# A change to a kernel

A Trainium2 kernel in raw Bass. Each change is traced through the code before it is run; then its result is given, and at the end why.

## The inputs

The reference program's inputs, by name, type and shape:

~~~text
x: float32 [64, 32, 128]
cond_1024: float32 [64, 128]
L0_cond_Wx: float32 [128, 128]
L0_cond_Wh: float32 [128, 128]
L0_cond_b: float32 [128]
L0_ffn_ws1: float32 [128, 128]
L0_ffn_bs1: float32 [128]
L0_ffn_ws2: float32 [128, 128]
L0_ffn_bs2: float32 [128]
L0_ffn_We1: float32 [31, 128, 128]
L0_ffn_Be1: float32 [31, 128]
L0_ffn_We2: float32 [31, 128, 128]
L0_ffn_Be2: float32 [31, 128]
L0_ffn_Wr: float32 [128, 31]
L0_ffn_br: float32 [31]
L1_cond_gate_w: float32 [384, 4]
L1_cond_gate_b: float32 [4]
L1_cond_time_w: float32 [128, 8]
L1_cond_time_b: float32 [8]
L1_cond_ew1: float32 [4, 128, 512]
L1_cond_eb1: float32 [4, 512]
L1_cond_ew2: float32 [4, 512, 128]
L1_cond_eb2: float32 [4, 128]
L1_cond_sw1: float32 [128, 512]
L1_cond_sb1: float32 [512]
L1_cond_sw2: float32 [512, 128]
L1_cond_sb2: float32 [128]
L1_ffn_gate_w: float32 [8, 128]
L1_ffn_w1: float32 [8, 128, 512]
L1_ffn_b1: float32 [8, 512]
L1_ffn_w2: float32 [8, 512, 128]
L1_ffn_b2: float32 [8, 128]
~~~

## The kernel

This version passes the check below. Parts that the changes do not touch are left out, as marked.

~~~python
from contextlib import ExitStack
import concourse.bass as bass
from concourse import mybir
ACT = mybir.ActivationFunctionType
ALU = mybir.AluOpType
AX = mybir.AxisListType.X
F32 = mybir.dt.float32
F32R = mybir.dt.float32r
BF16 = mybir.dt.bfloat16
I32 = mybir.dt.int32
U32 = mybir.dt.uint32
B, T, D = 64, 32, 128
NT = B * T
P = 128
TILES = NT // P
C0 = 512
J0 = NT // C0
C1 = 1024
E0, K0 = 31, 3
N0 = E0 + 1
EC, KC = 4, 2
NC_ = EC + 1
EF, KF = 8, 2
FC = 4
H = FC * P
GW = 32
# ... lines 27 to 30 left out
R_BC = R_B0 + N0
R_BF = R_BC + NC_ * FC
R_YC = R_BF + EF * FC
# ... lines 34 to 36 left out
SQ = 3
T0 = 4 * SQ
N_TOK0 = T0 * P
TR = 256
STR0 = N_TOK0 + TR
M0 = N_TOK0 // TR - 1
DYN0 = (N_TOK0 * K0 - K0) // TR
# ... lines 44 to 49 stand in the diff
N_A = J0 + NA
LAG0 = 3
# ... lines 52 to 58 stand in the diff
    return (0, SQ)[u] if u < 2 else (u + 1) % 2
def columns(e, q):
    a, b = q * C0, (q + 1) * C0
# ... lines 62 to 91 left out
STATIC = EF
# ... lines 93 to 98 left out
KB = 1024
WR = 4
def build(nc, x, cond, Wx, Wh, rb, ws1, bs1, ws2, bs2, We1, Be1, We2, Be2, Wr, br,
          cgw, cgb, ctw, ctb, ew1, eb1, ew2, eb2, sw1, sb1, sw2, sb2, fgw, fw1, fb1, fw2, fb2, out):
    ctx = ExitStack()
    with ctx:
        TOP = 207 * KB
        base = (nc.sbuf_base + 63) // 64 * 64
        ctx.enter_context(nc.sbuf_tensor("arena", [P, TOP // 4], F32))
        def at(name, offset, shape, dt):
            return nc.alloc_sbuf_tensor_at(name, shape, dt, offset=base + offset)
# ... lines 110 to 119 left out
        def sem(name):
            return ctx.enter_context(nc.semaphore(name))
        x_f = at("x_f", 0, [P, NT], F32)
        xrow_a = at("xrow_a", 96 * KB, [P, XR, 2, ROW], F32)
        xrow_b = at("xrow_b", 8 * KB, [P, NTAU - XR, 2, ROW], F32)
        h_f = at("h_f", 8 * KB, [P, NT], F32)
        c_f = at("c_f", 8 * KB, [P, NT], F32)
        w1d = at("w1d", 74 * KB, [P, 2, 2, H], F32R)
        in_hi = at("in_hi", 16 * KB, [P, NT], F32R)
        in_lo = at("in_lo", 24 * KB, [P, NT], F32R)
        hid2h = at("hid2h", 16 * KB, [P, FC, TS], F32R)
# ... lines 131 to 138 stand in the diff
        rawf_b = at("rawf_b", 84 * KB, [P, 2, H], F32)
        yg = at("yg", 109 * KB, [P, 2, C0], F32)
        g0a = at("g0a", 64 * KB, [P, 2, NG0, C0], F32)
        g0c = at("g0c", 8 * KB, [P, 2, 2, C0], F32)
        wc1 = at("wc1", 64 * KB, [P, NC_, 2, H], F32R)
        wc2 = at("wc2", 84 * KB, [P, NC_, 2, H], F32R)
        rawc1 = at("rawc1", 64 * KB, [P, NC_, 2, H], F32)
        rawc2 = at("rawc2", 84 * KB, [P, NC_, 2, H], F32)
# ... lines 147 to 154 stand in the diff
        hid_lo = at("hid_lo", 138 * KB, [P, RING, C0], F32R)
        wf1 = at("wf1", 150 * KB, [P, EF, 2, H], F32R)
        gates_T = at("gates_T", 167 * KB, [GW, NT], F32)
        stage0 = at("stage0", 84 * KB, [P, T0, D], F32)
        xr_a = at("xr_a", 16 * KB, [P, XR0 // 2, 2, D], F32)
# ... lines 160 to 169 stand in the diff
        bsb = at("bsb", 85 * KB, [P, 2, 2, D], F32)
        o2 = at("o2", 88 * KB, [P, TILES, D], F32)
        obias = at("obias", 88 * KB, [P, TILES, D], F32)
# ... lines 173 to 176 left out
        R0 = 90 * KB
# ... lines 178 to 180 left out
        taken = at("taken", R0 + 6 * KB, [P, TILES, GW], BF16)
# ... lines 182 to 184 left out
        take8 = at("take8", R0 + 12 * KB + 512, [P, TILES, 8], F32)
        ssum = at("ssum", R0 + 13 * KB, [P, TILES], F32)
        rsum = at("rsum", R0 + 13 * KB + 64, [P, TILES], F32)
# ... lines 188 to 194 stand in the diff
        cols = sb("cols", [P, ROWS], F32)
        ident = sb("ident", [P, P], F32)
        wx = sb("wx", [D, D], F32)
# ... lines 198 to 229 left out
        slot0 = sb("slot0", [P, T0, E0], F32)
        tops = sb("tops", [P, T0, 8], F32)
        idxy = sb("idxy", [P, T0, K0], I32)
        y_first = sb("y_first", [P, E0], F32)
        y_later = sb("y_later", [P, E0], F32)
        idx0 = sb("idx0", [P, T0, K0], I32)
        g3 = sb("g3", [P, T0, K0], F32)
        kk0 = sb("kk0", [P, M0], F32)
        base0 = sb("base0", [P, E0], F32)
        run0 = sb("run0", [P, E0], F32)
        u_cnt = sb("u_cnt", [P, E0], F32)
        u_m = sb("u_m", [P, E0], F32)
        u_end = sb("u_end", [P, E0], F32)
        u_e = sb("u_e", [1, DYN0], F32)
        u_off = sb("u_off", [1, DYN0], F32)
        u_real = sb("u_real", [1, DYN0], F32)
        tab0 = sb("tab0", [1, 2, DYN0], I32)
# ... lines 247 to 265 left out
        cf = sb("cf", [P, 32], F32)
# ... lines 267 to 281 left out
        ps = ctx.enter_context(nc.psum_tensor("ps", [P, 8, 512], F32))
        bank = lambda n: ps[:, n, :]
# ... lines 284 to 296 left out
        s_w0 = sem("s_w0")
        s_w0b = sem("s_w0b")
        s_wc = sem("s_wc")
        s_wc2 = sem("s_wc2")
        s_b2 = sem("s_b2")
        s_gd = sem("s_gd")
# ... lines 303 to 317 left out
        s_const = sem("s_const")
# ... lines 319 to 331 left out
        s_h = sem("s_h")
        s_inhi = sem("s_inhi")
        s_inlo = sem("s_inlo")
        s_res = sem("s_res")
# ... lines 336 to 339 left out
        s_gates = sem("s_gates")
# ... lines 341 to 354 stand in the diff
        s_sum0 = sem("s_sum0")
        s_back = sem("s_back")
# ... lines 357 to 364 stand in the diff
        s_x1lo = sem("s_x1lo")
        s_wcl = sem("s_wcl")
# ... lines 367 to 400 left out
        s_tab = sem("s_tab")
        s_tr = sem("s_tr")
        s_xhi = sem("s_xhi")
        s_xlo = sem("s_xlo")
        s_m1 = sem("s_m1")
# ... lines 406 to 417 left out
        def xr0(t):
            k = t % XR0
# ... lines 420 to 430 stand in the diff
            return nc.values_load_multi_w_load_instructions(
# ... lines 432 to 440 left out
        def added(eng, t):
            eng.wait_ge(s_sa[t % 2], 16 * 4 * K0 + 32 * (t // 2 + 1))
        def xrow(t):
            return xrow_a[:, t, :, :] if t < XR else xrow_b[:, t - XR, :, :]
        def merge(eng, parts):
            added(eng, NTAU - 1)
            for k in parts:
                eng.dma_start(o1[:, 4 * k:4 * k + 4, :], out_p[:, 4 * k:4 * k + 4, :]).then_inc(s_yst[k], 16)
            for k in parts:
                eng.wait_ge(s_sum, k + 1)
# ... lines 451 to 464 left out
        def _(sp):
# ... lines 466 to 485 left out
            assert len(small) == N_SMALL
# ... lines 487 to 500 stand in the diff
            past = multi(tabf[0:1, :], mybir.EngineType.SP, E0 * STR0)
            def fill(e):
                sp.dma_start(rows0(xd[bass.ds(past[e], TR), :]), zero0[:]).then_inc(s_fill, 16)
# ... lines 504 to 514 left out
            sp.dma_start(gt_d, gates_T[:, SQ * C0:NT]).then_inc(s_gd, 16)
            sp.wait_ge(s_gd, 16)
# ... lines 517 to 621 left out
        def _(pool):
# ... lines 623 to 631 left out
            def link(ins):
                made[0] += 1
                ins.then_inc(s_pk, 1)
                pool.wait_ge(s_pk, made[0])
# ... lines 636 to 647 left out
            link(G.tensor_scalar(base0[:], cf[:, 0:E0], float(STR0), 1.0, ALU.mult, ALU.add))
            link(G.tensor_copy(run0[:], base0[:]))
            link(G.memset(empty9[:], 0.0))
# ... lines 651 to 661 stand in the diff
                for i in range(4 * q, 4 * q + 4):
                    for k in range(K0):
                        G.indirect_dma_start(
# ... lines 665 to 722 stand in the diff
            for i in range(T0):
                for k in range(K0):
                    G.indirect_dma_start(
                        out=ygat[:, i, k, :], out_offset=None, in_=yd,
                        in_offset=bass.IndirectOffsetOnAxis(ap=idxy[:, i, k:k + 1].bitcast(U32), axis=0),
                        bounds_check=NT0 * TR - 1, oob_is_err=False).then_inc(s_gath[i // 4], 16)
            pool.wait_ge(s_back, SQ)
# ... lines 730 to 780 left out
        def _(act):
            A = nc.scalar
            act.dma_start(wx[:], Wx).then_inc(s_rnnw, 16)
            act.dma_start(rb_c[:], rb.unsqueeze(1)).then_inc(s_rnnw, 16)
# ... lines 785 to 789 left out
            def in_high(q):
# ... lines 791 to 804 stand in the diff
                A.activation(h_f[:, t * B:(t + 1) * B], ps[:, t % 2, 0:B], ACT.Tanh,
                             bias=rb_c[:, 0:1]).then_inc(s_h, 1)
# ... lines 807 to 816 stand in the diff
            def item0(n):
                e, q = DENSE[n]
# ... lines 819 to 859 stand in the diff
                else:
# ... lines 861 to 874 stand in the diff
                act.wait_ge(s_x1, SQ + k + 1)
                A.activation(in_hi[:, cut], x_f[:, cut], ACT.Copy).then_inc(s_x1hi, 1)
            x1_hi(0)
            x1_hi(1)
            def tokens_out(g):
                i, n, _ = GROUPS[g]
                act.wait_ge(s_ctp, g + 1)
                A.activation(stage[:, i:i + n, 0:D], bank(3)[:, 0:n * D].rearrange("p (i d) -> p i d", d=D),
                             ACT.Copy).then_inc(s_ctk, 1)
            for u in range(NU):
                e, q, lo, hi = UNITS[u]
                for f in range(FC):
                    n = FC * u + f
                    src = bank(4 + n % 4)[:, lo:hi]
                    bias = cols[:, R_BC + e * FC + f:R_BC + e * FC + f + 1]
# ... lines 890 to 895 left out
                    if not cast_by_vector(u, f):
                        if n >= RING:
                            act.wait_ge(s_y, n - RING + 1)
                        A.activation(hid_hi[:, n % RING, lo:hi], src, ACT.Gelu_apprx_tanh,
                                     bias=bias).then_inc(s_hia, 1)
# ... lines 901 to 979 left out
        def _(dve):
            chain = [0]
            def link(ins):
                chain[0] += 1
                ins.then_inc(s_v, 1)
                dve.wait_ge(s_v, chain[0])
# ... lines 986 to 1049 left out
            def stage_out(q):
                dve.wait_ge(s_htp, q + 1)
                V.tensor_copy(stage0[:, 4 * q:4 * q + 4, :].rearrange("p i d -> p (i d)"),
                              bank(4 + q % 2)).then_inc(s_st0, 1)
            def places0(q):
# ... lines 1055 to 1061 left out
                for i in range(4 * q, 4 * q + 4):
                    V.max(tops[:, i, :], slot0[:, i, :]).then_inc(s_v, 1)
                    chain[0] += 1
                dve.wait_ge(s_v, chain[0])
                V.tensor_scalar(idx0[:, cut, :], tops[:, cut, 0:K0], -1.0, None, ALU.add).then_inc(s_idx, 1)
                V.tensor_tensor(run0[:], run0[:], ranks[:, 4, :], ALU.add).then_inc(s_run, 1)
# ... lines 1068 to 1097 stand in the diff
                dve.wait_ge(s_v, chain[0])
                V.tensor_scalar(idxy[:], tops[:, :, 0:K0], -1.0, None, ALU.add).then_inc(s_idx, 1)
            def gates3(q):
                cut = slice(4 * q, 4 * q + 4)
                link(V.tensor_tensor(which[:], sloty[:, cut, :].unsqueeze(2).broadcast_to([P, 4, K0, E0]),
                                     tops[:, cut, 0:K0].unsqueeze(3).broadcast_to([P, 4, K0, E0]), ALU.is_equal))
                link(V.tensor_tensor(which[:], which[:], gates[:, cut, 0:E0].unsqueeze(2).broadcast_to([P, 4, K0, E0]),
                                     ALU.mult))
# ... lines 1106 to 1116 stand in the diff
                route0(q, 0)
                if q < SQ:
# ... lines 1119 to 1125 left out
                if q == 1:
                    biases_and_modulation()
# ... lines 1128 to 1133 stand in the diff
                k = n - J0
                if n < N_A:
                    dve.wait_ge(s_g0a[k // NG0 % 2], 16 * (k // NG0 // 2 + 1))
# ... lines 1137 to 1154 stand in the diff
                dve.wait_ge(s_gath[q], 16 * (4 * K0 + (T0 * K0 if q == 2 else 0)))
                for k in range(K0):
                    for i in tiles:
                        if k == 0:
                            op = V.tensor_scalar(ygat[:, i, 0, :], ygat[:, i, 0, :], g3[:, i, 0:1], None, ALU.mult)
                        else:
                            op = V.scalar_tensor_tensor(ygat[:, i, 0, :], ygat[:, i, k, :], g3[:, i, k:k + 1],
                                                        ygat[:, i, 0, :], ALU.mult, ALU.add)
                        if k < K0 - 1:
                            op.then_inc(s_v, 1)
                            chain[0] += 1
                        else:
# ... lines 1167 to 1195 stand in the diff
                    dve.wait_ge(s_yst[t % 4], 16 * (t // 4))
# ... lines 1197 to 1220 stand in the diff
                dve.wait_ge(s_res, 4)
                if q < SQ:
                    dve.wait_ge(s_back, q + 1)
                else:
                    dve.wait_ge(s_y0, N_ITEMS0)
                V.tensor_tensor(x_f[:, cut], x_f[:, cut], bank(q), ALU.add).then_inc(s_x1, 1)
            def x1_lo(k):
# ... lines 1228 to 1230 left out
                V.tensor_tensor(in_lo[:, cut], x_f[:, cut], in_hi[:, cut].bitcast(F32), ALU.subtract).then_inc(s_x1lo, 1)
# ... lines 1232 to 1428 left out
            dve.wait_ge(s_tab, 5)
            _, expert_of = nc.values_load_multi_w_load_instructions(
# ... lines 1431 to 1437 stand in the diff
                dve.wait_ge(s_exf, t + 1)
# ... lines 1439 to 1447 left out
                V.tensor_tensor(g_f[:, t % 4, :].unsqueeze(2), exf[:, t % 4, :, e], rsum_f[:].unsqueeze(2),
                                ALU.mult).then_inc(s_g, 1)
# ... lines 1450 to 1484 left out
        def _(pe):
            M = nc.tensor
            def mm3(o, wts, src, start=True, stop=True):
                (wa, wb), (va, vb) = wts, src
                M.matmul(o, wa, va, start=start, stop=False, skip_group_check=True)
                M.matmul(o, wa, vb, start=False, stop=False, skip_group_check=True)
                return M.matmul(o, wb, va, start=False, stop=stop, skip_group_check=True)
# ... lines 1492 to 1517 left out
            def gates_turn(q, k):
# ... lines 1519 to 1534 left out
            def ranks0(q):
# ... lines 1536 to 1540 left out
                M.matmul(to[:, 0:4, :], below[:], taken[:, 4 * q:4 * q + 4, 0:E0], start=True, stop=False,
                         skip_group_check=True)
                for i in range(4):
                    op = M.matmul(to[:, i + 1:5, :], ones_b[:],
                                  taken[:, 4 * q + i:4 * q + i + 1, 0:E0].broadcast_to([P, 4 - i, E0]),
                                  start=False, stop=i == 3, skip_group_check=True)
                op.then_inc(s_rk, 1)
            between = {t: [] for t in range(T + 1)}
# ... lines 1549 to 1555 stand in the diff
                between[i // 2].append((x_tile, i))
# ... lines 1557 to 1563 stand in the diff
                    pe.wait_ge(s_cond, 1)
                    prev = cond2[:, 0, :]
                else:
                    pe.wait_ge(s_h, t)
# ... lines 1568 to 1574 stand in the diff
                    work[0](*work[1:])
                if t == 18:
                    pe.wait_ge(s_small, 16 * N_SMALL)
                    M.transpose(ps[:, 6, 128:128 + ROWS], rows[:], ident[0:ROWS, 0:ROWS]).then_inc(s_rowp, 1)
# ... lines 1579 to 1582 left out
            pe.wait_ge(s_h, T)
            logits(3, 3)
            for work in between[T]:
                work[0](*work[1:])
# ... lines 1587 to 1607 stand in the diff
                    pe.wait_ge(s_lg, 4)
                M.matmul(bank(j), be2[:], gates_T[:, j * C0:(j + 1) * C0], start=True, stop=False,
                         skip_group_check=True)
# ... lines 1611 to 1619 left out
            def turn0(t):
                pe.wait_ge(s_ld[t % XR0], 16 * (t // XR0 + 1))
                if t >= 2:
                    pe.wait_ge(s_xlo, t - 1)
# ... lines 1624 to 1626 left out
                op.then_inc(s_tr, 1)
            def first0(t):
                pe.wait_ge(s_xlo, t + 1)
# ... lines 1630 to 1661 stand in the diff
                turn0(t)
            for n in range(N_A - LAG0, N_A):
                second0(n)
            pe.wait_ge(s_tab, 3)
            expert_of0 = multi(tab0[0:1, 1, :], mybir.EngineType.PE, E0)
# ... lines 1667 to 1673 left out
            def back(q):
                pe.wait_ge(s_sum0, 4 * q + 4)
                if q < 2:
                    pe.wait_ge(s_yo, NT0 - 1 + q)
# ... lines 1678 to 1854 left out
def kernel(**inputs):
# ... lines 1856 to 1861 left out
    for name in _INS:
        a = _np.ascontiguousarray(inputs[name])
        arrays[f"in_{name}_dram"] = a
        args.append(nc.dram_tensor(f"in_{name}_dram", a.shape, _mybir.dt.from_np(a.dtype), kind="ExternalInput").ap())
    args.append(nc.dram_tensor("out_0_dram", (B, T, D), F32, kind="ExternalOutput").ap())
# ... lines 1867 to 1869 left out
~~~

## The check

Each version is built for the chip and then run in the instruction-level simulator with its race detector on. The run must end, and the outputs must be finite and agree with the reference within bounds. A version can fail by a data race, a semaphore race, a deadlock, NaN or inf, wrong values, a read of memory that it has not written, or a refusal by the build. The simulator fills memory that was never written with NaN and refuses most reads of bytes that still belong to an earlier tile.

## Change 1, to the kernel above

~~~diff
--- before.py
+++ after.py
@@ -44,6 +44,7 @@
 NT0 = E0 + DYN0
 ROWS0 = E0 * STR0 + TR
 XR0 = 12
+WC_AT = list(range(8, 28, 4)) + list(range(32, 47, 3))
 DENSE = [(0, q) for q in range(J0)] + [(e, SQ) for e in range(1, N0)]
 N_ITEMS0 = len(DENSE)
 NA = 15
@@ -52,7 +53,6 @@
 NG0 = 5
 ORDER = [0, SQ] + list(range(1, SQ))
 N_BLK = N0 // 4
-VB = 4
 Q1 = NT // C0
 SEEN = {0: (0, NT), 1: (0, NT), 2: None, 3: (T_HEAD * B, NT), 4: (0, NT)}
 def y_bank(u):
@@ -131,8 +131,7 @@
         hid2l = at("hid2l", 20 * KB, [P, FC, TS], F32R)
         xs_hl = at("xs_hl", 24 * KB, [P, 3, 2, TS], F32R)
         w1 = at("w1", 32 * KB, [P, 2, N0, D], F32R)
-        w2 = at("w2", 135 * KB, [P, 2, N0, D], F32R)
-        raw1 = at("raw1", 48 * KB, [P, N0, D], F32)
+        raw1 = at("raw1", 135 * KB, [P, N0, D], F32)
         raw2 = at("raw2", 151 * KB, [P, N0, D], F32)
         wf2 = at("wf2", 32 * KB, [P, EF, FC, 2, P], F32R)
         rawf_a = at("rawf_a", 64 * KB, [P, 2, H], F32)
@@ -147,8 +146,6 @@
         b2diag = at("b2diag", 0, [P, TILES, D], F32)
         xtok = at("xtok", 114 * KB, [P, 2, 4, D], F32)
         hid0 = at("hid0", 109 * KB, [P, 3, C0], F32)
-        hid_hi0 = at("hid_hi0", 115 * KB, [P, 4, C0], F32R)
-        hid_lo0 = at("hid_lo0", 123 * KB, [P, 3, C0], F32R)
         yg0 = at("yg0", 129 * KB, [P, 3, C0], F32)
         hid = at("hid", 118 * KB, [P, 4, C0], F32)
         hid_hi = at("hid_hi", 126 * KB, [P, RING, C0], F32R)
@@ -160,10 +157,8 @@
         xr_b = at("xr_b", 24 * KB, [P, XR0 // 2, 2, D], F32)
         yr = at("yr", 167 * KB, [P, 4, 2, D], F32)
         hr = at("hr", 171 * KB, [P, 3, TR], F32)
-        xs0 = at("xs0", 175 * KB, [P, 3, 2, TR], F32R)
-        hr_hi = at("hr_hi", 181 * KB, [P, 3, TR], F32R)
-        hr_lo = at("hr_lo", 184 * KB, [P, 3, TR], F32R)
-        w1d0 = at("w1d0", 187 * KB, [P, 2, 2, D], F32R)
+        xs0 = at("xs0", 175 * KB, [P, 3, TR], F32)
+        w1d0 = at("w1d0", 187 * KB, [P, 2, D], F32)
         zero0 = at("zero0", 189 * KB, [P, 2, D], F32)
         ygat = at("ygat", 168 * KB, [P, T0, K0, D], F32)
         ysb = at("ysb", 82 * KB, [P, 3, 2, D], F32)
@@ -188,7 +183,7 @@
         u_cmp = at("u_cmp", R0 + 2 * KB, [P, E0, E0], F32)
         u_past = at("u_past", R0 + 7 * KB, [1, DYN0, E0], F32)
         u_pm = at("u_pm", R0 + 9 * KB + 512, [1, DYN0, E0], F32)
-        sloty = at("sloty", R0 + 7 * KB, [P, T0, E0], F32)
+        sloty = at("sloty", R0 + 12 * KB, [P, T0, E0], F32)
         later = at("later", R0 + 9 * KB + 512, [P, T0, E0], F32)
         which = at("which", R0 + 2 * KB, [P, 4, K0, E0], F32)
         rows = sb("rows", [ROWS, P], F32)
@@ -341,14 +336,13 @@
         s_gTp = sem("s_gTp")
         s_gT = sem("s_gT")
         s_v = sem("s_v")
-        s_whi = [sem(f"s_whi{k}") for k in range(2)]
-        s_wlv = [sem(f"s_wlv{k}") for k in range(2)]
-        s_wlp = [sem(f"s_wlp{k}") for k in range(2)]
+        s_whi = sem("s_whi")
+        s_wlo = sem("s_wlo")
+        s_wch = sem("s_wch")
         s_htp = sem("s_htp")
         s_st0 = sem("s_st0")
         s_w1d0 = sem("s_w1dz")
         s_thi = sem("s_thi")
-        s_tlo = sem("s_tlo")
         s_ty = sem("s_ty")
         s_yo = sem("s_yo")
         s_g3 = sem("s_g3")
@@ -357,8 +351,6 @@
         s_z0 = sem("s_z0")
         s_hid0 = sem("s_hid0")
         s_hg0 = sem("s_hg0")
-        s_hi0 = sem("s_hi0")
-        s_lo0 = sem("s_lo0")
         s_y0 = sem("s_y0")
         s_x1 = sem("s_x1")
         s_x1hi = sem("s_x1hi")
@@ -420,11 +412,6 @@
             return (xr_a, xr_b)[k // (XR0 // 2)][:, k % (XR0 // 2), :, :]
         def z_bank(n):
             return 4 + (n if n < N_A else n - N_A) % 4
-        def low_of(eng, layer, e):
-            if e // 4 < VB:
-                eng.wait_ge(s_wlv[layer], e // 4 + 1)
-            else:
-                eng.wait_ge(s_wlp[layer], e // 4 - VB + 1)
         def rows0(r):
             return r.rearrange("(p a) d -> p a d", a=2)
         def multi(row, engine, most):
@@ -487,14 +474,10 @@
             for dst, src in small:
                 sp.dma_start(dst, src).then_inc(s_small, 16)
             half = N0 // 2
-            for first, raw, routed, shared in ((True, raw1, We1, ws1), (True, raw2, We2, ws2),
-                                               (False, raw1, We1, ws1), (False, raw2, We2, ws2)):
-                if first:
-                    sp.dma_start(raw[:, 0, :], shared).then_inc(s_w0, 16)
-                    sp.dma_start(raw[:, 1:half, :], routed[0:half - 1].rearrange("e k f -> k e f")).then_inc(s_w0, 16)
-                else:
-                    sp.dma_start(raw[:, half:N0, :],
-                                 routed[half - 1:E0].rearrange("e k f -> k e f")).then_inc(s_w0b, 16)
+            for raw, routed, shared, landed in ((raw1, We1, ws1, s_w0), (raw2, We2, ws2, s_w0b)):
+                sp.dma_start(raw[:, 0, :], shared).then_inc(landed, 16)
+                sp.dma_start(raw[:, 1:half, :], routed[0:half - 1].rearrange("e k f -> k e f")).then_inc(landed, 16)
+                sp.dma_start(raw[:, half:N0, :], routed[half - 1:E0].rearrange("e k f -> k e f")).then_inc(landed, 16)
             sp.wait_ge(s_away, 2)
             sp.dma_start(rows0(xd[E0 * STR0:ROWS0, :]), zero0[:]).then_inc(s_fill, 16)
             sp.wait_ge(s_tab, 1)
@@ -651,11 +634,6 @@
             G.memset(empty9[:, :, D:D + 1].bitcast(I32), AWAY).then_inc(s_away, 1)
             pool.wait_ge(s_xp, TILES)
             G.memset(zero0[:], 0.0).then_inc(s_away, 1)
-            def in_low(q):
-                cut = slice(q * C0, (q + 1) * C0)
-                pool.wait_ge(s_inhi, q + 1)
-                G.tensor_tensor(in_lo[:, cut], h_f[:, cut], in_hi[:, cut].bitcast(F32),
-                                ALU.subtract).then_inc(s_inlo, 1)
             def scatter0(q):
                 pool.wait_ge(s_idx, q + 1)
                 pool.wait_ge(s_st0, q + 1)
@@ -665,58 +643,29 @@
                             out=xd, out_offset=bass.IndirectOffsetOnAxis(ap=idx0[:, i, k:k + 1].bitcast(U32), axis=0),
                             in_=stage0[:, i, :], in_offset=None, bounds_check=ROWS0 - 1, oob_is_err=False
                         ).then_inc(s_disp, 16)
-            in_low(0)
-            scatter0(0)
-            in_low(1)
-            in_low(2)
-            scatter0(1)
-            in_low(3)
-            scatter0(2)
-            for b in range(VB, N_BLK):
-                for layer, (w, raw) in enumerate(((w1, raw1), (w2, raw2))):
-                    pool.wait_ge(s_whi[layer], b + 1)
-                    cut = slice(4 * b, 4 * b + 4)
-                    G.tensor_tensor(w[:, 1, cut, :], raw[:, cut, :], w[:, 0, cut, :].bitcast(F32),
-                                    ALU.subtract).then_inc(s_wlp[layer], 1)
-            for q in range(4):
+            def residual(q):
                 cut = slice(q * C0, (q + 1) * C0)
-                pool.wait_ge(*((s_x1, q + 1) if q < SQ else (s_h, T)))
                 G.tensor_tensor(x_f[:, cut], x_f[:, cut], h_f[:, cut], ALU.add).then_inc(s_res, 1)
-            def split_c(w, raws, e):
-                raw = raws[:, e, 1, :]
-                link(G.tensor_copy(w[:, e, 0, :], raw))
-                G.tensor_tensor(w[:, e, 1, :], raw, w[:, e, 0, :].bitcast(F32), ALU.subtract).then_inc(s_wcl, 1)
-            pool.wait_ge(s_tab, 3)
-            shape = [P, T0, E0]
-            link(G.tensor_tensor(y_later[:], u_end[:], u_m[:], ALU.subtract))
-            link(G.tensor_tensor(y_later[:], y_later[:], cf[:, 0:E0], ALU.subtract))
-            link(G.tensor_scalar(y_later[:], y_later[:], float(TR), float(TR * (E0 - 1)), ALU.mult, ALU.add))
-            link(G.tensor_scalar(y_first[:], cf[:, 0:E0], float(TR), 1.0, ALU.mult, ALU.add))
-            link(G.tensor_tensor(sloty[:], slot0[:], base0[:].unsqueeze(1).broadcast_to(shape), ALU.subtract))
-            link(G.tensor_scalar(later[:], sloty[:], float(TR), None, ALU.is_ge))
-            link(G.tensor_tensor(later[:], later[:], y_later[:].unsqueeze(1).broadcast_to(shape), ALU.mult))
-            link(G.tensor_tensor(sloty[:], sloty[:], later[:], ALU.add))
-            link(G.tensor_tensor(sloty[:], sloty[:], y_first[:].unsqueeze(1).broadcast_to(shape), ALU.add))
-            G.tensor_tensor(sloty[:], sloty[:], taken[:, 0:T0, 0:E0], ALU.mult).then_inc(s_const, 1)
-            pool.wait_ge(s_wc, 32)
-            for e in range(NC_):
-                split_c(wc1, rawc1, e)
-            pool.wait_ge(s_wc2, 16 * NC_)
+            pool.wait_ge(s_h, 9)
+            residual(0)
+            for q in range(SQ):
+                scatter0(q)
+            for q in range(1, 4):
+                if q < SQ:
+                    pool.wait_ge(s_x1, q + 1)
+                residual(q)
             pool.wait_ge(s_tab, 3)
             expert_of0 = multi(tab0[0:1, 1, :], mybir.EngineType.Pool, E0)
             pool.wait_ge(s_cols, 1)
+            pool.wait_ge(s_w0, 48)
             for j in range(DYN0):
                 t = E0 + j
-                if j == 0:
-                    low_of(pool, 0, N0 - 1)
                 if j >= 2:
                     pool.wait_ge(s_m1, t - 1)
                     pool.wait_ge(s_thi, t - 1)
-                G.tensor_copy(w1d0[:, j % 2, :, :], w1[:, :, bass.ds(expert_of0[j], 1), :].rearrange(
-                    "p o e f -> p (o e) f").bitcast(F32)).then_inc(s_w1d0, 1)
+                G.tensor_copy(w1d0[:, j % 2, :], raw1[:, bass.ds(expert_of0[j], 1), :].rearrange("p e f -> p (e f)")
+                              ).then_inc(s_w1d0, 1)
                 G.tensor_copy(b1d0[:, j % 2:j % 2 + 1], cols[:, bass.ds(expert_of0[j], 1)]).then_inc(s_w1d0, 1)
-                if j % 2 and j // 2 < NC_:
-                    split_c(wc2, rawc2, j // 2)
             for k in range(4):
                 pool.wait_ge(s_yst[k], 16 * (NT0 // 4))
             pool.wait_ge(s_idx, SQ + 1)
@@ -791,14 +740,11 @@
                 cut = slice(q * C0, (q + 1) * C0)
                 act.wait_ge(s_h, 8 * q + 8)
                 A.activation(in_hi[:, cut], h_f[:, cut], ACT.Copy).then_inc(s_inhi, 1)
-            def w_high(b, layer):
-                act.wait_ge(s_w0, 64)
-                if b >= N_BLK // 2:
-                    act.wait_ge(s_w0b, 32)
+            def w_high(b):
+                act.wait_ge(s_w0, 48)
                 cut = slice(4 * b, 4 * b + 4)
-                A.activation((w1, w2)[layer][:, 0, cut, :], (raw1, raw2)[layer][:, cut, :], ACT.Copy).then_inc(s_whi[layer], 1)
-            blocks = [(b, layer) for b in range(N_BLK) for layer in range(2)]
-            slots = (16, 18, 19, 20, 22, 23, 24, 26, 27, 28, 30)
+                A.activation(w1[:, 0, cut, :], raw1[:, cut, :], ACT.Copy).then_inc(s_whi, 1)
+            slots = (18, 19, 20, 22, 24, 26, 27, 28)
             act.wait_ge(s_rnnw, 64)
             for t in range(T):
                 act.wait_ge(s_step, t + 1)
@@ -807,10 +753,8 @@
                 if t % 8 == 5 and t > 8:
                     q = t // 8 - 1
                     route_exp(q, slice(4 * q, 4 * q + 4), E0, q + 1)
-                if t % 8 == 1 and t > 8:
-                    in_high(t // 8 - 1)
                 if t in slots:
-                    w_high(*blocks[slots.index(t)])
+                    w_high(slots.index(t))
             in_high(3)
             route_exp(3, slice(12, 16), E0, 4)
             act.wait_ge(s_cols, 1)
@@ -819,41 +763,21 @@
                 act.wait_ge(s_z0, n + 1)
                 if n >= 3:
                     if n - 3 < J0:
-                        act.wait_ge(s_lo0, n - 2)
+                        act.wait_ge(s_y0, n - 2)
                     else:
                         act.wait_ge(s_hg0, n - 2 - J0)
                 A.activation(hid0[:, n % 3, :], bank(z_bank(n)), ACT.Gelu,
                              bias=cols[:, R_B0 + e:R_B0 + e + 1]).then_inc(s_hid0, 1)
-            def hi0(n):
-                if n < J0:
-                    act.wait_ge(s_hid0, n + 1)
-                    src = hid0[:, n % 3, :]
-                else:
-                    act.wait_ge(s_hg0, n + 1 - J0)
-                    src = yg0[:, n % 3, :]
-                if n >= 4:
-                    act.wait_ge(s_y0, n - 3)
-                A.activation(hid_hi0[:, n % 4, :], src, ACT.Copy).then_inc(s_hi0, 1)
-            def items0(a, b):
-                for n in range(a, b):
-                    item0(n)
-                    if n > a:
-                        hi0(n - 1)
-                    if n < len(blocks) - len(slots):
-                        w_high(*blocks[len(slots) + n])
-                hi0(b - 1)
-            items0(0, N_A)
-            def x_high(t):
-                act.wait_ge(s_tr, t + 1)
-                if t >= 3:
-                    act.wait_ge(s_m1, t - 2)
-                A.activation(xs0[:, t % 3, 0, :], bank(4 + t % 2)[:, 0:TR],
-                             ACT.Copy).then_inc(s_xhi, 1)
-            act.wait_ge(s_gd, 16)
-            x_high(0)
-            x_high(1)
+            for n in range(N_A):
+                item0(n)
+            def wc_high(k):
+                w, raw, e = (wc1, rawc1, k) if k < NC_ else (wc2, rawc2, k - NC_)
+                if k < NC_:
+                    act.wait_ge(s_wc, 32)
+                else:
+                    act.wait_ge(s_wc2, 16 * NC_)
+                A.activation(w[:, e, 0, :], raw[:, e, 1, :], ACT.Copy).then_inc(s_wch, 1)
             for t in range(NT0):
-                src = bank(6 + t % 2)[:, 0:TR]
                 act.wait_ge(s_m1, t + 1)
                 if t < E0:
                     bias = cols[:, R_B0 + 1 + t:R_B0 + 2 + t]
@@ -861,14 +785,12 @@
                     act.wait_ge(s_w1d0, 2 * (t - E0) + 2)
                     bias = b1d0[:, (t - E0) % 2:(t - E0) % 2 + 1]
                 if t >= 3:
-                    act.wait_ge(s_tlo, t - 2)
-                A.activation(hr[:, t % 3, :], src, ACT.Gelu, bias=bias)
-                if t >= 3:
                     act.wait_ge(s_ty, t - 2)
-                A.activation(hr_hi[:, t % 3, :], src, ACT.Gelu, bias=bias).then_inc(s_thi, 1)
-                if t + 2 < NT0:
-                    x_high(t + 2)
-            items0(N_A, N_ITEMS0)
+                A.activation(hr[:, t % 3, :], bank(6 + t % 2)[:, 0:TR], ACT.Gelu, bias=bias).then_inc(s_thi, 1)
+                if t in WC_AT:
+                    wc_high(WC_AT.index(t))
+            for n in range(N_A, N_ITEMS0):
+                item0(n)
             def x1_hi(k):
                 q = ORDER[k]
                 cut = slice(q * C0, (q + 1) * C0)
@@ -1068,30 +990,54 @@
                 dve.wait_ge(s_run, q + 1)
             def pads():
                 V.tensor_scalar(tabf[:], run0[0:1, :], -1.0, None, ALU.add).then_inc(s_tab, 1)
-            def tables0():
-                link(V.tensor_tensor(u_cnt[:], run0[:], base0[:], ALU.subtract))
-                link(V.tensor_tensor(u_cmp[:, :, 0:M0], u_cnt[:].unsqueeze(2).broadcast_to([P, E0, M0]),
-                                     kk0[:].unsqueeze(1).broadcast_to([P, E0, M0]), ALU.is_gt))
-                link(V.tensor_reduce(u_m[:], u_cmp[:, :, 0:M0], AX, ALU.add))
-                link(V.tensor_tensor(u_cmp[:], cf[:, 0:E0].unsqueeze(2).broadcast_to([P, E0, E0]),
-                                     cf[:, 0:E0].unsqueeze(1).broadcast_to([P, E0, E0]), ALU.is_ge))
-                link(V.tensor_tensor(u_cmp[:], u_cmp[:], u_m[:].unsqueeze(1).broadcast_to([P, E0, E0]), ALU.mult))
-                link(V.tensor_reduce(u_end[:], u_cmp[:], AX, ALU.add))
-                link(V.tensor_tensor(u_past[:], cf[0:1, 0:DYN0].unsqueeze(2).broadcast_to([1, DYN0, E0]),
-                                     u_end[0:1, :].unsqueeze(1).broadcast_to([1, DYN0, E0]), ALU.is_ge))
-                link(V.tensor_reduce(u_e[:], u_past[:], AX, ALU.add))
-                link(V.tensor_tensor(u_pm[:], u_past[:], u_m[0:1, :].unsqueeze(1).broadcast_to([1, DYN0, E0]), ALU.mult))
-                link(V.tensor_reduce(u_off[:], u_pm[:], AX, ALU.add))
-                link(V.tensor_tensor(u_off[:], cf[0:1, 1:DYN0 + 1], u_off[:], ALU.subtract))
-                link(V.tensor_scalar(u_off[:], u_off[:], float(M0), float(TR), ALU.min, ALU.mult))
-                link(V.tensor_scalar(u_real[:], u_e[:], float(E0), None, ALU.is_lt))
-                link(V.tensor_tensor(u_off[:], u_off[:], u_real[:], ALU.mult))
-                V.scalar_tensor_tensor(tab0[:, 0, :], u_e[:], float(STR0), u_off[:], ALU.mult,
-                                       ALU.add).then_inc(s_tab, 1)
-                V.tensor_scalar(tab0[:, 1, :], u_e[:], float(E0 - 1), 1.0, ALU.min, ALU.add).then_inc(s_tab, 1)
-                dve.wait_ge(s_tab, 3)
+            def tables0(part):
+                if part == 0:
+                    link(V.tensor_tensor(u_cnt[:], run0[:], base0[:], ALU.subtract))
+                    link(V.tensor_tensor(u_cmp[:, :, 0:M0], u_cnt[:].unsqueeze(2).broadcast_to([P, E0, M0]),
+                                         kk0[:].unsqueeze(1).broadcast_to([P, E0, M0]), ALU.is_gt))
+                    link(V.tensor_reduce(u_m[:], u_cmp[:, :, 0:M0], AX, ALU.add))
+                elif part == 1:
+                    link(V.tensor_tensor(u_cmp[:], cf[:, 0:E0].unsqueeze(2).broadcast_to([P, E0, E0]),
+                                         cf[:, 0:E0].unsqueeze(1).broadcast_to([P, E0, E0]), ALU.is_ge))
+                elif part == 2:
+                    link(V.tensor_tensor(u_cmp[:], u_cmp[:], u_m[:].unsqueeze(1).broadcast_to([P, E0, E0]),
+                                         ALU.mult))
+                elif part == 3:
+                    link(V.tensor_reduce(u_end[:], u_cmp[:], AX, ALU.add))
+                elif part == 4:
+                    link(V.tensor_tensor(u_past[:], cf[0:1, 0:DYN0].unsqueeze(2).broadcast_to([1, DYN0, E0]),
+                                         u_end[0:1, :].unsqueeze(1).broadcast_to([1, DYN0, E0]), ALU.is_ge))
+                    link(V.tensor_reduce(u_e[:], u_past[:], AX, ALU.add))
+                elif part == 5:
+                    link(V.tensor_tensor(u_pm[:], u_past[:], u_m[0:1, :].unsqueeze(1).broadcast_to([1, DYN0, E0]),
+                                         ALU.mult))
+                    link(V.tensor_reduce(u_off[:], u_pm[:], AX, ALU.add))
+                else:
+                    link(V.tensor_tensor(u_off[:], cf[0:1, 1:DYN0 + 1], u_off[:], ALU.subtract))
+                    link(V.tensor_scalar(u_off[:], u_off[:], float(M0), float(TR), ALU.min, ALU.mult))
+                    link(V.tensor_scalar(u_real[:], u_e[:], float(E0), None, ALU.is_lt))
+                    link(V.tensor_tensor(u_off[:], u_off[:], u_real[:], ALU.mult))
+                    V.scalar_tensor_tensor(tab0[:, 0, :], u_e[:], float(STR0), u_off[:], ALU.mult,
+                                           ALU.add).then_inc(s_tab, 1)
+                    V.tensor_scalar(tab0[:, 1, :], u_e[:], float(E0 - 1), 1.0, ALU.min, ALU.add).then_inc(s_tab, 1)
+                    dve.wait_ge(s_tab, 3)
+            def rows_of_results(part):
+                shape = [P, T0, E0]
+                if part == 0:
+                    link(V.tensor_tensor(y_later[:], u_end[:], u_m[:], ALU.subtract))
+                    link(V.tensor_tensor(y_later[:], y_later[:], cf[:, 0:E0], ALU.subtract))
+                    link(V.tensor_scalar(y_later[:], y_later[:], float(TR), float(TR * (E0 - 1)), ALU.mult, ALU.add))
+                    link(V.tensor_scalar(y_first[:], cf[:, 0:E0], float(TR), 1.0, ALU.mult, ALU.add))
+                elif part == 1:
+                    link(V.tensor_tensor(sloty[:], slot0[:], base0[:].unsqueeze(1).broadcast_to(shape), ALU.subtract))
+                    link(V.scalar_tensor_tensor(later[:], sloty[:], float(TR),
+                                                y_later[:].unsqueeze(1).broadcast_to(shape), ALU.is_ge, ALU.mult))
+                elif part == 2:
+                    link(V.tensor_tensor(sloty[:], sloty[:], later[:], ALU.add))
+                    link(V.tensor_tensor(sloty[:], sloty[:], y_first[:].unsqueeze(1).broadcast_to(shape), ALU.add))
+                else:
+                    link(V.tensor_tensor(sloty[:], sloty[:], taken[:, 0:T0, 0:E0], ALU.mult))
             def results0():
-                dve.wait_ge(s_const, 8)
                 for i in range(T0):
                     V.max(tops[:, i, :], sloty[:, i, :]).then_inc(s_v, 1)
                     chain[0] += 1
@@ -1106,11 +1052,10 @@
                 V.tensor_reduce(g3[:, cut, :], which[:], AX, ALU.add).then_inc(s_g3, 1)
                 dve.wait_ge(s_g3, q + 1)
             def w_low(b):
-                for layer, (w, raw) in enumerate(((w1, raw1), (w2, raw2))):
-                    dve.wait_ge(s_whi[layer], b + 1)
-                    cut = slice(4 * b, 4 * b + 4)
-                    V.tensor_tensor(w[:, 1, cut, :], raw[:, cut, :], w[:, 0, cut, :].bitcast(F32),
-                                    ALU.subtract).then_inc(s_wlv[layer], 1)
+                dve.wait_ge(s_whi, b + 1)
+                cut = slice(4 * b, 4 * b + 4)
+                V.tensor_tensor(w1[:, 1, cut, :], raw1[:, cut, :], w1[:, 0, cut, :].bitcast(F32),
+                                ALU.subtract).then_inc(s_wlo, 1)
             dve.wait_ge(s_const, 7)
             for q in range(4):
                 dve.wait_ge(s_h, 8 * q + 8)
@@ -1128,6 +1073,10 @@
                     dve.wait_ge(s_cols, 1)
                 if q == 2:
                     w_low(0)
+                    w_low(1)
+            cut = slice(SQ * C0, NT)
+            dve.wait_ge(s_inhi, 1)
+            V.tensor_tensor(in_lo[:, cut], h_f[:, cut], in_hi[:, cut].bitcast(F32), ALU.subtract).then_inc(s_inlo, 1)
             gates_T_out(3)
             def hg0(n):
                 dve.wait_ge(s_hid0, n + 1)
@@ -1137,18 +1086,13 @@
                 else:
                     dve.wait_ge(s_g0a[(k - NA) // 2 % 2], 16 * ((k - NA) // 4 + 3 - (k - NA) // 2 % 2))
                 if n >= 3 + J0:
-                    dve.wait_ge(s_lo0, n - 2)
+                    dve.wait_ge(s_y0, n - 2)
                 V.tensor_tensor(yg0[:, n % 3, :], hid0[:, n % 3, :], dense_gate(n), ALU.mult).then_inc(s_hg0, 1)
-            def lo0(n):
-                dve.wait_ge(s_hi0, n + 1)
-                if n >= 3:
-                    dve.wait_ge(s_y0, n - 2)
-                src = hid0[:, n % 3, :] if n < J0 else yg0[:, n % 3, :]
-                V.tensor_tensor(hid_lo0[:, n % 3, :], src, hid_hi0[:, n % 4, :].bitcast(F32),
-                                ALU.subtract).then_inc(s_lo0, 1)
             def shared_out(q):
                 cut = slice(q * C0, (q + 1) * C0)
                 dve.wait_ge(s_y0, q + 1)
+                if q == 0:
+                    dve.wait_ge(s_res, 1)
                 V.tensor_tensor(x_f[:, cut], x_f[:, cut], bank(q), ALU.add).then_inc(s_x1, 1)
             def combine(q, part):
                 tiles = range(4 * q + 2 * part, 4 * q + 2 * part + 2)
@@ -1167,29 +1111,29 @@
                             op.then_inc(s_sum0, 1)
                     if k < K0 - 1:
                         dve.wait_ge(s_v, chain[0])
-            def items0(a, b):
-                for n in range(a, b):
-                    if n >= J0:
-                        hg0(n)
-                    if n > a:
-                        lo0(n - 1)
-                    if n == 1:
-                        w_low(1)
-                        tables0()
-                    if n == 3:
-                        w_low(2)
-                    if n == 5:
-                        w_low(3)
-                    if 8 <= n < 8 + SQ:
-                        shared_out(n - 8)
-                    if n in (N_ITEMS0 - 3, N_ITEMS0 - 1):
-                        combine(0, (n - N_ITEMS0 + 3) // 2)
-                lo0(b - 1)
-            items0(0, N_A)
-            def x_low(t):
-                dve.wait_ge(s_xhi, t + 1)
-                V.tensor_tensor(xs0[:, t % 3, 1, :], bank(4 + t % 2)[:, 0:TR],
-                                xs0[:, t % 3, 0, :].bitcast(F32), ALU.subtract).then_inc(s_xlo, 1)
+            for n in range(N_A):
+                if n >= J0:
+                    hg0(n)
+                if n < J0 or n in (5, 7):
+                    w_low(2 + n if n < J0 else 6 + (n - 5) // 2)
+                if n < 7:
+                    tables0(n)
+                elif n < 11:
+                    rows_of_results(n - 7)
+                elif n == 11:
+                    results0()
+                elif n < 12 + SQ:
+                    shared_out(n - 12)
+            def x_out(t):
+                dve.wait_ge(s_tr, t + 1)
+                if t >= 3:
+                    dve.wait_ge(s_m1, t - 2)
+                V.tensor_copy(xs0[:, t % 3, :], bank(4 + t % 2)[:, 0:TR]).then_inc(s_xlo, 1)
+            def wc_low(k):
+                w, raw, e = (wc1, rawc1, k) if k < NC_ else (wc2, rawc2, k - NC_)
+                dve.wait_ge(s_wch, k + 1)
+                V.tensor_tensor(w[:, e, 1, :], raw[:, e, 1, :], w[:, e, 0, :].bitcast(F32),
+                                ALU.subtract).then_inc(s_wcl, 1)
             def y_out(t):
                 dve.wait_ge(s_ty, t + 1)
                 if t >= 4:
@@ -1197,24 +1141,21 @@
                 V.tensor_copy(yr[:, t % 4, :, :].rearrange("p a d -> p (a d)"), bank(t % 2)[:, 0:TR]
                               ).then_inc(s_yo, 1)
             dve.wait_ge(s_gd, 16)
-            x_low(0)
-            x_low(1)
+            x_out(0)
+            x_out(1)
             for t in range(NT0 + 2):
-                if t < NT0:
-                    dve.wait_ge(s_thi, t + 1)
-                    if t >= 3:
-                        dve.wait_ge(s_ty, t - 2)
-                    V.tensor_tensor(hr_lo[:, t % 3, :], hr[:, t % 3, :], hr_hi[:, t % 3, :].bitcast(F32),
-                                    ALU.subtract).then_inc(s_tlo, 1)
                 if t >= 2:
                     y_out(t - 2)
                 if t + 2 < NT0:
-                    x_low(t + 2)
-                if t == 18:
-                    results0()
-                if t in (20, 21, 22):
-                    gates3(t - 20)
-            items0(N_A, N_ITEMS0)
+                    x_out(t + 2)
+                if t in (4, 6, 8):
+                    gates3(t // 2 - 2)
+                if t - 1 in WC_AT:
+                    wc_low(WC_AT.index(t - 1))
+            for n in range(N_A, N_ITEMS0):
+                hg0(n)
+                if n >= N_ITEMS0 - 2:
+                    combine(0, n - N_ITEMS0 + 2)
             def x1(k):
                 q = ORDER[k]
                 cut = slice(q * C0, (q + 1) * C0)
@@ -1431,7 +1372,7 @@
                 tab[0:1, 1, 0:DYN], engines=[mybir.EngineType.DVE], min_val=0, max_val=EF - 1,
                 skip_runtime_bounds_check_because="tables() holds every value below its limit")
             def split_x(t):
-                dve.wait_ge(s_xhi, NT0 + t + 1)
+                dve.wait_ge(s_xhi, t + 1)
                 V.tensor_tensor(xs_hl[:, t % 3, 1, :], bank(t % 2)[:, 0:TS], xs_hl[:, t % 3, 0, :].bitcast(F32),
                                 ALU.subtract).then_inc(s_xlo, 1)
             def gate_f(t):
@@ -1549,7 +1490,7 @@
             for q in range(SQ):
                 for half in range(2):
                     between[8 * q + 10 + half].append((rows_turn, q, half))
-                between[8 * q + 14].append((ranks0, q))
+                between[8 * q + 15].append((ranks0, q))
             for k in range(3):
                 between[28 + 2 * k - k // 2].append((logits, 3, k))
             for i in range(2, TILES):
@@ -1557,7 +1498,7 @@
             for k in range(4):
                 for q in range(3):
                     between[8 * q + 8 + k // 2].append((logits, q, k))
-                    between[min(T, 8 * q + (16 if k == 0 else 19 + k))].append((gates_turn, q, k))
+                    between[min(T, 8 * q + 19 + k)].append((gates_turn, q, k))
             x_part(0)
             for t in range(T):
                 if t == 0:
@@ -1568,7 +1509,7 @@
                     prev = h_f[:, (t - 1) * B:t * B]
                 M.matmul(ps[:, t % 2, 0:B], wh[:], prev, start=False, stop=True).then_inc(s_step, 1)
                 if t + 1 < T:
-                    M.matmul(ps[:, (t + 1) % 2, P:2 * P], wx[:], x_f[:, 0:P], start=True, stop=True,
+                    M.matmul(ps[:, (t + 1) % 2, P:2 * P], wx[:], ident[:], start=True, stop=True,
                              skip_group_check=True)
                     x_part(t + 1)
                 for work in between[t]:
@@ -1587,21 +1528,29 @@
             def item0(n):
                 e, q = DENSE[n]
                 cut = slice(q * C0, (q + 1) * C0)
-                low_of(pe, 0, e)
                 if n < J0:
-                    pe.wait_ge(s_inlo, n + 1)
                     pe.wait_ge(*((s_st0, SQ), (s_st0, SQ), (s_mod, 1), (s_run, SQ))[n])
-                elif n < N_A or n >= N_A + 4:
+                    pe.wait_ge(s_w0, 48)
+                    M.matmul(bank(z_bank(n)), raw1[:, 0, :], h_f[:, cut], start=True, stop=True).then_inc(s_z0, 1)
+                    return
+                if n < N_A or n >= N_A + 4:
                     pe.wait_ge(s_hid0, n - 3)
                 else:
                     pe.wait_ge(*((s_xlo, NT0 - 1), (s_xlo, NT0), (s_thi, NT0 - 1), (s_thi, NT0))[n - N_A])
+                pe.wait_ge(s_inlo, 1)
+                pe.wait_ge(s_wlo, e // 4 + 1)
                 mm3(bank(z_bank(n)), (w1[:, 0, e, :], w1[:, 1, e, :]), (in_hi[:, cut], in_lo[:, cut])).then_inc(s_z0, 1)
             def second0(n):
                 e, q = DENSE[n]
-                low_of(pe, 1, e)
-                pe.wait_ge(s_lo0, n + 1)
-                mm3(bank(q), (w2[:, 0, e, :], w2[:, 1, e, :]), (hid_hi0[:, n % 4, :], hid_lo0[:, n % 3, :]),
-                    start=False, stop=q < SQ).then_inc(s_y0, 1)
+                if n < J0:
+                    pe.wait_ge(s_w0b, 48)
+                    pe.wait_ge(s_hid0, n + 1)
+                    src = hid0[:, n % 3, :]
+                else:
+                    pe.wait_ge(s_hg0, n - J0 + 1)
+                    src = yg0[:, n % 3, :]
+                M.matmul(bank(q), raw2[:, e, :], src, start=False, stop=q < SQ, skip_group_check=True
+                         ).then_inc(s_y0, 1)
             def open0(j):
                 pe.wait_ge(s_gT, 4 if j == 3 else j + 1)
                 if j == 2:
@@ -1630,32 +1579,23 @@
                 if t >= 2:
                     pe.wait_ge(s_thi, t - 1)
                 if t < E0:
-                    low_of(pe, 0, t + 1)
-                    wts = w1[:, 0, t + 1, :], w1[:, 1, t + 1, :]
+                    wts = raw1[:, t + 1, :]
                 else:
                     j = t - E0
                     pe.wait_ge(s_w1d0, 2 * j + 2)
-                    wts = w1d0[:, j % 2, 0, :], w1d0[:, j % 2, 1, :]
-                mm3(bank(6 + t % 2)[:, 0:TR], wts,
-                    (xs0[:, t % 3, 0, :], xs0[:, t % 3, 1, :])).then_inc(s_m1, 1)
+                    wts = w1d0[:, j % 2, :]
+                M.matmul(bank(6 + t % 2)[:, 0:TR], wts, xs0[:, t % 3, :], start=True, stop=True).then_inc(s_m1, 1)
             def out0(t):
-                if t < E0:
-                    low_of(pe, 1, t + 1)
-                    e = slice(t + 1, t + 2)
-                else:
-                    e = bass.ds(expert_of0[t - E0], 1)
-                pe.wait_ge(s_tlo, t + 1)
+                e = slice(t + 1, t + 2) if t < E0 else bass.ds(expert_of0[t - E0], 1)
+                pe.wait_ge(s_thi, t + 1)
                 if t < 2:
                     pe.wait_ge(s_x1, t + 1)
                 else:
                     pe.wait_ge(s_yo, t - 1)
-                high, low = (w2[:, k, e, :].rearrange("p e f -> p (e f)") for k in range(2))
                 for a in range(2):
-                    s = slice(a * P, (a + 1) * P)
-                    o = bank(t % 2)[:, s]
-                    M.matmul(o, hr_hi[:, t % 3, s], high, start=True, stop=False, skip_group_check=True)
-                    M.matmul(o, hr_hi[:, t % 3, s], low, start=False, stop=False, skip_group_check=True)
-                    op = M.matmul(o, hr_lo[:, t % 3, s], high, start=False, stop=True, skip_group_check=True)
+                    op = M.matmul(bank(t % 2)[:, a * P:(a + 1) * P], hr[:, t % 3, a * P:(a + 1) * P],
+                                  raw2[:, e, :].rearrange("p e f -> p (e f)"), start=True, stop=True,
+                                  skip_group_check=True)
                 op.then_inc(s_ty, 1)
             pe.wait_ge(s_hid0, N_A)
             for t in range(2):
~~~

### Trace

1. The hunks in order.
- `WC_AT` = 8,12,16,20,24,32,35,38,41,44 is added; `VB` goes.
- `w2` goes. `raw1` moves from 48 KB to 135 KB. `hid_hi0`, `hid_lo0`, `hr_hi`, `hr_lo` go. `xs0` and `w1d0` become plain F32. `sloty` moves from R0+7 KB to R0+12 KB.
- Semaphores: `s_whi`, `s_wlo`, `s_wch` are new; `s_tlo`, `s_hi0`, `s_lo0` and the old lists go.
- SP: three DMAs each on `s_w0` and `s_w0b`.
- Pool: `in_low`, low splits, `sloty` work and `split_c` go; `residual(0)` comes early.
- ACT: one Gelu per tile, no `x_high`, new `wc_high`.
- DVE: `tables0` and `rows_of_results` in parts, `x_out`, `wc_low`; `results0` and `gates3` earlier; `split_x` waits `t + 1`.
- PE: turns moved, dummy matmul reads `ident`, plain F32 matmuls.

2. Space. `w1` is 2·32·128·4 = 32 KB at 32..64. `raw1` is 16 KB at 135..151 and `raw2` is 151..167, together the old `w2` range. `yg0` ends at 135. `xs0` is 175..178, `w1d0` 187..188. No printed tensor collides during this phase; the later `hid_lo` at 138 already had to follow `w2`.

3. Early residual. Does Pool change `x_f[:, 0:512]` while the recurrence reads it? `pool.wait_ge(s_h, 9)` means step 8 has been activated, after PE's `s_step` 9. PE had by then run `x_part(0)` to `x_part(8)`, and columns 0..511 serve steps 0..7. The Trainium skill states that matmuls complete in program order. The dummy matmul that read `x_f[:, 0:P]` in every step but the last now reads `ident`, so the one late reader shown is gone. `shared_out(0)` adds to the same columns after `dve.wait_ge(s_res, 1)`. Residuals 1 and 2 wait `s_x1` 2 and 3; 3 follows them. Ordered.

4. `h_f` now feeds PE in items 0..3. PE waited `s_h` T before. Could a later writer at 8..16 KB (`g0c`) come too soon? `s_res` 4 follows `s_x1` 3, which follows `s_y0` 3, which follows items 0..3 on PE because LAG0 is 3. A load that waits `s_res` 4 is safe; SP's own wait is left out.

5. Weights. ACT waits `s_w0` 48, the total of three DMAs, so no partial count passes. Eight slots give eight blocks, `N_BLK` = 8. DVE makes blocks 0,1 at q = 2, 2..5 at n = 0..3, 6 at n = 5, 7 at n = 7. PE item n = 4 has e = 1 and waits `s_wlo` 1; n = 18 has e = 15 and waits 4; n = 34 has e = 31 and waits 8. Items 0..3 wait `s_w0` 48 and read `raw1` directly; `second0` waits `s_w0b` 48. `s_inhi` now has a single increment before the q = 3 split, and `s_inlo` 1 follows it. Closed.

6. Ring buffers of the dense items. `hid0[n % 3]`: n = 3 waits `s_y0` 1 (second of item 0), n = 7 waits `s_hg0` 1, which is `hg0(4)`. `yg0`: n = 7 waits `s_y0` 5, the second of item 4. PE issues item 3 before `second0(0)`, and ACT's item 3 needs exactly that second; item 7 waits `s_hid0` 4. No cycle.

7. Expert tiles. `x_out(t)` waits `s_tr` t+1 and, from t = 3, `s_m1` t-2, the last reader of `xs0[t % 3]`. `hr[t % 3]` waits `s_ty` t-2. `first0` waits `s_thi` t-1 for bank 6 + t%2. `turn0` waits `s_xlo` t-1 for bank 4 + t%2. `y_out(t - 2)` precedes `x_out(t + 2)` in each trip; the removed `s_thi` wait only loosened DVE. At t = 47 the counts are `s_xlo` 48 and `s_thi` 48, which items 19..22 wait for.

8. ACT no longer waits `s_gd`. `hr` slot 2 is 173..174 KB, inside `gates_T` columns 1536..2047 that SP copies out. Is that ordered? DVE waits `s_gd` 16 before `x_out(0)`; `s_xlo` leads to `first0`, then `s_m1`, then ACT. The chain holds.

9. `w1d0` copies `raw1` under `s_w0` 48. For j ≥ 2 it waits `s_m1` t-1, the reader two tiles back. The index is at most 31 of 32 experts. Closed.

10. Tables. Parts 0..6 run at n = 0..6, so `s_tab` 3 now comes after `hg0(6)`. `hg0(6)` needs the first `g0a` batch (k = 2). SP prints a wait of `s_tab` 1 before the fills, and `gt_d` next; ten lines between are left out. A wait for `s_tab` 3 there would lock, but none is printed. `run0`, `u_m` and `u_end` are chained by `link`.

11. `sloty` is 12·31·4 = 1488 bytes at 102..103.45 KB, over `take8`, `ssum` and `rsum` of the routing, finished on DVE. `later` at 99.5 KB follows the last read of `u_pm` through `link`. `rawc2` expert 4 half 1 is 102..104 KB. Is it loaded before `gates3` reads `sloty`? The old `sloty` (97..98.45) lay under expert 3 half 1 (98..100), so expert 3's load had to follow `gates3`. SP's waits are left out; a common wait covers both, and separate waits cannot be judged here.

12. Splits of `wc`. `wc_high(0)` runs at t = 8 after `s_wc` 32, `wc_low(0)` at DVE trip 9 after `s_wch` 1. DVE trip 9 needs `s_m1` 9 for `x_out(11)`, already met by ACT's t = 8, so no cycle. `wc2` starts at t = 32; the old Pool needed `s_wc2` before the copies for tile 31, so that wait is reachable. The old `s_wc` need was also only for tile 31; where SP issues that load is left out. The high half of `wc2` expert 2 is 92..94 KB, over `which`, last used at t = 8. `s_wcl` counts in the same order to 10.

13. `s_xhi` loses 48 increments and `split_x` drops NT0 accordingly. Other waits on it, if any, are left out. `gates_turn(q, 0)` and `ranks0` only move later; turn k = 3 keeps its place, so DVE's last dependence is unchanged. The new F32 operands sit in SBUF with PSUM outputs of at most 512 columns, which is legal.

14. Weighing. No printed line leads to a failure. The riskiest printed access is `hr` over `gates_T` without ACT's own wait, closed by `dve.wait_ge(s_gd, 16)` ahead of `x_out(0)`. What remains is unseen: SP's order around `s_tab` and `s_wc` (a hang), and the `rawc2` load over the moved `sloty` (a race). A pass is the forecast.

Verdict before the run: it passes the check (chance of passing: 71 in 100).

### Result

The version passed the check. It also gave the right result on a Trainium2 chip.

## Why change 1 passed

A near version failed with a data race:

~~~text
RaceCondition: Single-core race (core 0)
READ(x_f_49) without proper synchronization with prior op WRITE(x_f_49) which is Pool instruction #30, but this READ is only synchronized with Pool instructions through #29.
Prior Instruction I-1318 :  PL TensorTensor wait:S[s_h]>=9 out=[dt.float32@x_f_49_set:[[2048, 128], [1, 512]]] in=[dt.float32@x_f_49_set:[[2048, 128], [1, 512]], dt.float32@h_f_52_set:[[2048, 128], [1, 512]]] op=AluOpType.add  update:S[s_res]++1
[cut]
~~~

From that version to this one:

~~~diff
--- before.py
+++ after.py
@@ -1092,4 +1092,6 @@
                 cut = slice(q * C0, (q + 1) * C0)
                 dve.wait_ge(s_y0, q + 1)
+                if q == 0:
+                    dve.wait_ge(s_res, 1)
                 V.tensor_tensor(x_f[:, cut], x_f[:, cut], bank(q), ALU.add).then_inc(s_x1, 1)
             def combine(q, part):
~~~

The riskiest spot is the early residual. Pool now adds `h_f` into `x_f` columns 0..511 right after `pool.wait_ge(s_h, 9)`, long before the shared expert's output is added to the same columns by `shared_out(0)` on DVE. In the old code Pool's add waited `s_x1` q + 1, so DVE's add came first and Pool followed. Now the order is reversed for q = 0, and DVE's own `dve.wait_ge(s_y0, q + 1)` follows PE, not Pool. The line that orders the two read-modify-writes is `if q == 0: dve.wait_ge(s_res, 1)`.

The near version lacks only that line. Its message names the Pool `TensorTensor` with `wait:S[s_h]>=9` and `update:S[s_res]++1` as the prior write of `x_f`, columns 0..511, and a READ synchronized with Pool only through #29, one instruction short of #30. The reader is cut off; likely it is the `V.tensor_tensor` of `shared_out(0)`, since the added wait sits directly before it and cures the race.

The rule comes from the message and the architecture page: engines run in parallel and only a semaphore orders them. For q = 1 and 2 the order still runs the old way, through `s_x1` 2 and 3. The recurrence's reads are covered because steps 0..7 read those columns and `s_h` 9 follows them.

The trace in hindsight. The forecast was right. Step 3 decided it: it set the early `residual(0)` against the recurrence and against `shared_out(0)` and closed the second with `s_res` 1, the very line the near version lacks.

Step 10 miscounts in "ten lines between are left out": lines 504 to 514 are eleven. It is also false there that `run0` is chained by `link` on DVE: the add into `run0` in `places0` carries `.then_inc(s_run, 1)`, and `dve.wait_ge(s_run, q + 1)` orders it; of the three only `u_m` and `u_end` go through DVE's `link`. Neither slip changes the verdict.

The result settles the open doubts: no hang from SP's order around `s_tab` and `s_wc`, and no race of the `rawc2` load with the moved `sloty`. Steps 4, 10, 11, 12 and 13 leaned on left-out lines.

To carry over. When an in-place add on one engine is moved ahead of another engine's add to the same columns, check that the wait between them has been reversed too, for exactly the quarter that moved.
